# First raw-Bass version of the fused ShuffleNet-style block: grouped 1x1 convolution, depthwise 3x3, grouped 1x1 convolution, folded batch norms and residual, on hand-placed semaphores

A Trainium2 kernel in raw Bass, reviewed for correctness before it was run.

## The reference

~~~python
import numpy as np
import jax
import jax.numpy as jnp
def _softmax(x, axis=-1):
    return jax.nn.softmax(x, axis=axis)
def _gelu(x):
    return jax.nn.gelu(x, approximate=True)
def _silu(x):
    return jax.nn.silu(x)
def _sigmoid(x):
    return jax.nn.sigmoid(x)
def _layernorm(x, axis=-1, eps=1e-5):
    m = jnp.mean(x, axis=axis, keepdims=True)
    v = jnp.var(x, axis=axis, keepdims=True)
    return (x - m) / jnp.sqrt(v + eps)
def _scatter_add(tgt, idx, src, axis=0):
    return tgt.at[idx].add(src)
def _segment_sum(src, seg, n):
    return jax.ops.segment_sum(src, seg, n)
kernel_name = 'mk_conv_seq_d1_conv_nhwc512_499dba'
def setup_inputs(seed: int = 0):
    np.random.seed(seed)
    _w = jnp.asarray
    def _rec_inputs():
        import jax
        import jax.numpy as jnp
        _gk = jax.random.key(seed)
        x = -8.268e-05 + 0.9999 * jax.random.normal(jax.random.fold_in(_gk, 1), (32, 56, 56, 512), jnp.float32)
        return x
    x = _rec_inputs()
    def _L0_conv_setup():
        import jax, jax.numpy as jnp
        import numpy as np
        EPS = 0.001
        G = 8
        def bn(x, gamma, beta, mean, var):
            return gamma * (x - mean) * jax.lax.rsqrt(var + EPS) + beta
        def group_conv1x1(x, w, b):
            n, h, wd, c = x.shape
            g = w.shape[0]
            xg = x.reshape(n, h, wd, g, c // g)
            y = jnp.einsum('nhwgc,gcd->nhwgd', xg, w)
            return y.reshape(n, h, wd, -1) + b
        def channel_shuffle(x, g):
            n, h, w, c = x.shape
            return x.reshape(n, h, w, g, c // g).transpose(0, 1, 2, 4, 3).reshape(n, h, w, c)
        def depthwise3x3(x, w, b):
            c = x.shape[-1]
            y = jax.lax.conv_general_dilated(x, w, window_strides=(1, 1), padding='SAME', dimension_numbers=('NHWC', 'HWIO', 'NHWC'), feature_group_count=c)
            return y + b
        key = jax.random.key(seed)
        ks = jax.random.split(key, 4)
        N, H, W, C = (32, 56, 56, 512)
        B = C // 4
        d = {'x': jax.random.normal(ks[0], (N, H, W, C), jnp.float32), 'w1': jax.random.normal(ks[1], (G, C // G, B // G), jnp.float32) * 0.05, 'b1': jnp.zeros((B,), jnp.float32), 'dw_w': jax.random.normal(ks[2], (3, 3, 1, B), jnp.float32) * 0.05, 'dw_b': jnp.zeros((B,), jnp.float32), 'w2': jax.random.normal(ks[3], (G, B // G, C // G), jnp.float32) * 0.05, 'b2': jnp.zeros((C,), jnp.float32)}
        for i, ch in [(1, B), (2, B), (3, B), (4, C)]:
            d[f'bn{i}_g'] = jnp.ones((ch,), jnp.float32)
            d[f'bn{i}_b'] = jnp.zeros((ch,), jnp.float32)
            d[f'bn{i}_m'] = jnp.zeros((ch,), jnp.float32)
            d[f'bn{i}_v'] = jnp.ones((ch,), jnp.float32)
        return d
    _L0_conv_all = _L0_conv_setup()
    _L0_conv_in = {k: v for k, v in _L0_conv_all.items() if k in ('w1', 'b1', 'bn1_g', 'bn1_b', 'bn1_m', 'bn1_v', 'dw_w', 'dw_b', 'bn2_g', 'bn2_b', 'bn2_m', 'bn2_v', 'bn3_g', 'bn3_b', 'bn3_m', 'bn3_v', 'w2', 'b2', 'bn4_g', 'bn4_b', 'bn4_m', 'bn4_v', )}
    del _L0_conv_all
    return {
        "x": x,
        "L0_conv_w1": _L0_conv_in["w1"],
        "L0_conv_b1": _L0_conv_in["b1"],
        "L0_conv_bn1_g": _L0_conv_in["bn1_g"],
        "L0_conv_bn1_b": _L0_conv_in["bn1_b"],
        "L0_conv_bn1_m": _L0_conv_in["bn1_m"],
        "L0_conv_bn1_v": _L0_conv_in["bn1_v"],
        "L0_conv_dw_w": _L0_conv_in["dw_w"],
        "L0_conv_dw_b": _L0_conv_in["dw_b"],
        "L0_conv_bn2_g": _L0_conv_in["bn2_g"],
        "L0_conv_bn2_b": _L0_conv_in["bn2_b"],
        "L0_conv_bn2_m": _L0_conv_in["bn2_m"],
        "L0_conv_bn2_v": _L0_conv_in["bn2_v"],
        "L0_conv_bn3_g": _L0_conv_in["bn3_g"],
        "L0_conv_bn3_b": _L0_conv_in["bn3_b"],
        "L0_conv_bn3_m": _L0_conv_in["bn3_m"],
        "L0_conv_bn3_v": _L0_conv_in["bn3_v"],
        "L0_conv_w2": _L0_conv_in["w2"],
        "L0_conv_b2": _L0_conv_in["b2"],
        "L0_conv_bn4_g": _L0_conv_in["bn4_g"],
        "L0_conv_bn4_b": _L0_conv_in["bn4_b"],
        "L0_conv_bn4_m": _L0_conv_in["bn4_m"],
        "L0_conv_bn4_v": _L0_conv_in["bn4_v"],
    }
def reference(x, L0_conv_w1, L0_conv_b1, L0_conv_bn1_g, L0_conv_bn1_b, L0_conv_bn1_m, L0_conv_bn1_v, L0_conv_dw_w, L0_conv_dw_b, L0_conv_bn2_g, L0_conv_bn2_b, L0_conv_bn2_m, L0_conv_bn2_v, L0_conv_bn3_g, L0_conv_bn3_b, L0_conv_bn3_m, L0_conv_bn3_v, L0_conv_w2, L0_conv_b2, L0_conv_bn4_g, L0_conv_bn4_b, L0_conv_bn4_m, L0_conv_bn4_v):
    import jax
    import jax.numpy as jnp
    def _L0_conv_ref(x, w1, b1, bn1_g, bn1_b, bn1_m, bn1_v, dw_w, dw_b, bn2_g, bn2_b, bn2_m, bn2_v, bn3_g, bn3_b, bn3_m, bn3_v, w2, b2, bn4_g, bn4_b, bn4_m, bn4_v):
        import jax, jax.numpy as jnp
        import numpy as np
        EPS = 0.001
        G = 8
        def bn(x, gamma, beta, mean, var):
            return gamma * (x - mean) * jax.lax.rsqrt(var + EPS) + beta
        def group_conv1x1(x, w, b):
            n, h, wd, c = x.shape
            g = w.shape[0]
            xg = x.reshape(n, h, wd, g, c // g)
            y = jnp.einsum('nhwgc,gcd->nhwgd', xg, w)
            return y.reshape(n, h, wd, -1) + b
        def channel_shuffle(x, g):
            n, h, w, c = x.shape
            return x.reshape(n, h, w, g, c // g).transpose(0, 1, 2, 4, 3).reshape(n, h, w, c)
        def depthwise3x3(x, w, b):
            c = x.shape[-1]
            y = jax.lax.conv_general_dilated(x, w, window_strides=(1, 1), padding='SAME', dimension_numbers=('NHWC', 'HWIO', 'NHWC'), feature_group_count=c)
            return y + b
        h = group_conv1x1(x, w1, b1)
        h = jax.nn.relu(bn(h, bn1_g, bn1_b, bn1_m, bn1_v))
        h = channel_shuffle(h, G)
        h = bn(depthwise3x3(h, dw_w, dw_b), bn2_g, bn2_b, bn2_m, bn2_v)
        h = bn(h, bn3_g, bn3_b, bn3_m, bn3_v)
        h = bn(group_conv1x1(h, w2, b2), bn4_g, bn4_b, bn4_m, bn4_v)
        return jax.nn.relu(x + h)
    def _gn(v, G=32, eps=1e-5):
        B_, H_, W_, C_ = v.shape
        g = v.reshape(B_, H_, W_, G, C_ // G)
        m = jnp.mean(g, axis=(1, 2, 4), keepdims=True)
        s = jnp.var(g, axis=(1, 2, 4), keepdims=True)
        return ((g - m) / jnp.sqrt(s + eps)).reshape(v.shape)
    def _ln_c(v, eps=1e-6):
        m = jnp.mean(v, axis=-1, keepdims=True)
        s = jnp.var(v, axis=-1, keepdims=True)
        return (v - m) / jnp.sqrt(s + eps)
    def _ln_t(v, eps=1e-5):
        m = jnp.mean(v, axis=-1, keepdims=True)
        s = jnp.var(v, axis=-1, keepdims=True)
        return (v - m) / jnp.sqrt(s + eps)
    def _to_tokens(v):
        B_, H_, W_, C_ = v.shape
        return v.reshape(B_, H_ * W_, C_)
    def _from_tokens(t, like):
        return t.reshape(like.shape)
    x = _L0_conv_ref(x, L0_conv_w1, L0_conv_b1, L0_conv_bn1_g, L0_conv_bn1_b, L0_conv_bn1_m, L0_conv_bn1_v, L0_conv_dw_w, L0_conv_dw_b, L0_conv_bn2_g, L0_conv_bn2_b, L0_conv_bn2_m, L0_conv_bn2_v, L0_conv_bn3_g, L0_conv_bn3_b, L0_conv_bn3_m, L0_conv_bn3_v, L0_conv_w2, L0_conv_b2, L0_conv_bn4_g, L0_conv_bn4_b, L0_conv_bn4_m, L0_conv_bn4_v)
    return x
_drawn_inputs = setup_inputs
def setup_inputs(seed=0):
    import zlib
    import numpy as np
    out = dict(_drawn_inputs(seed))
    spreads = {'L0_conv_b1': (0.0, 0.8),
     'L0_conv_bn1_g': (1.0, 0.6),
     'L0_conv_bn1_b': (0.0, 0.8),
     'L0_conv_bn1_m': (0.0, 0.8),
     'L0_conv_bn1_v': (1.0, 0.6),
     'L0_conv_dw_b': (0.0, 0.373),
     'L0_conv_bn2_g': (1.0, 0.6),
     'L0_conv_bn2_b': (0.0, 0.349),
     'L0_conv_bn2_m': (0.0, 0.349),
     'L0_conv_bn2_v': (1.0, 0.6),
     'L0_conv_bn3_g': (1.0, 0.6),
     'L0_conv_bn3_b': (0.0, 0.461),
     'L0_conv_bn3_m': (0.0, 0.344),
     'L0_conv_bn3_v': (1.0, 0.6),
     'L0_conv_b2': (0.0, 0.1),
     'L0_conv_bn4_g': (1.0, 0.577),
     'L0_conv_bn4_b': (0.0, 0.1),
     'L0_conv_bn4_m': (0.0, 0.1),
     'L0_conv_bn4_v': (1.0, 0.6)}
    factors = {'L0_conv_w1': 6.776, 'L0_conv_dw_w': 5.215}
    for name, (base, spread) in spreads.items():
        noise = np.random.default_rng([zlib.crc32(name.encode()), seed]).standard_normal(out[name].shape)
        drawn = base * np.exp(spread * noise) if base else spread * noise
        out[name] = jnp.asarray(drawn.astype(out[name].dtype))
    for name, factor in factors.items():
        out[name] = (out[name] * factor).astype(out[name].dtype)
    return out
~~~

## The kernel

A first version; none has passed the check yet.

The kernel streams the image in 112 chunks of 896 pixels through a seven-slot ring. It transposes each chunk on the PE and runs the first grouped convolution as four block-diagonal matmuls. The depthwise taps are split between the PE (two diagonal matmuls) and the Vector engine (seven fused multiply-adds).
The batch norms are folded into scales and biases during setup, and the channel shuffle is absorbed by permuting parameters and `w2` rows. The residual plus bias is seeded into PSUM by the Vector engine, and the second convolution accumulates onto it. ReLU then writes back into the `x` slot, which is stored from there.

~~~python
import concourse.bass as bass
from concourse import mybir
from contextlib import ExitStack
FP32 = mybir.dt.float32
ALU = mybir.AluOpType
ACT = mybir.ActivationFunctionType
P = 128
N_IMG, H, W, C = 32, 56, 56, 512
GROUPS = 8
B = C // 4
KC = C // P
CIN, MID = C // GROUPS, B // GROUPS
EPS = 1e-3
TILES = 7
CHUNK = TILES * P
HALF_ROWS = CHUNK // W // 2
HALF = HALF_ROWS * W
HALVES_PER_IMAGE = H // HALF_ROWS
RING = 7
LOOPS = N_IMG * H * W // CHUNK // RING
LAG = 3
AHEAD = 3
T_BANKS, OUT_BANKS = 2, 3
PE_TAPS = [(-1, 0), (1, 0)]
DVE_TAPS = [(dr, dc) for dc in (-1, 1) for dr in (0, -1, 1)] + [(0, 0)]
TAP0 = 0
DW_B, G2, B2, M2, V2, G3, B3, M3, V3, C1_B, G1, B1, M1, V1 = range(9, 23)
N_PAR = 23
O_B, O_G4, O_B4, O_M4, O_V4 = range(5)
def tap_column(dr, dc):
    return TAP0 + 3 * (dr + 1) + dc + 1
def region(q, dr, dc):
    r0 = 1 if q == 0 and dr == -1 else 0
    r1 = HALF_ROWS - 1 if q == HALVES_PER_IMAGE - 1 and dr == 1 else HALF_ROWS
    return r0, r1, max(0, -dc), W - max(0, dc)
def build(nc, x, w1, w2, par_mid, par_out, out):
    x_c = x.rearrange("(t p) c -> p t c", p=P)
    out_c = out.rearrange("(t p) c -> p t c", p=P)
    ctx = ExitStack()
    with ctx:
        def sb(name, shape):
            return ctx.enter_context(nc.sbuf_tensor(name, shape, FP32))
        def pb(name):
            return ctx.enter_context(nc.psum_tensor(name, [P, 512], FP32))
        def sem(name):
            return ctx.enter_context(nc.semaphore(name))
        x_sb = sb("x_sb", [P, RING, TILES, C])
        xT = sb("xT", [P, KC, CHUNK])
        r_sb = sb("r_sb", [P, RING * CHUNK])
        s_sb = sb("s_sb", [P, RING * CHUNK])
        w1_sb = sb("w1_sb", [P, KC, 2 * MID])
        w2_sb = sb("w2_sb", [P, C])
        par = sb("par", [P, N_PAR])
        po = sb("po", [P, 5, C])
        bias_sb = sb("bias_sb", [P, C])
        ident = sb("ident", [P, P])
        diag = sb("diag", [P, len(PE_TAPS), P])
        beta_b = sb("beta_b", [P, P])
        tmp = sb("tmp", [P, 16])
        newton = sb("newton", [P, C])
        sq_in, sq_out = sb("sq_in", [P, 3 + C]), sb("sq_out", [P, 3 + C])
        t_ps = [pb(f"t_ps{i}") for i in range(T_BANKS)]
        o_ps = [pb(f"o_ps{i}") for i in range(OUT_BANKS)]
        c_ps = pb("c_ps")
        d_ps = [pb(f"d_ps{i}") for i in range(2)]
        loaded = [sem(f"loaded{i}") for i in range(RING)]
        stored = [sem(f"stored{i}") for i in range(RING)]
        params_in = sem("params_in")
        zeroed = sem("zeroed")
        ident_done = sem("ident_done")
        sqrt_in, sqrt_done = sem("sqrt_in"), sem("sqrt_done")
        prep = sem("prep")
        weights_ready = sem("weights_ready")
        beta_done = sem("beta_done")
        banks_written = sem("banks_written")
        setup_done = sem("setup_done")
        t_done = sem("t_done")
        xt_ready = sem("xt_ready")
        c1_done = sem("c1_done")
        r_ready = sem("r_ready")
        taps_done = sem("taps_done")
        dchain = sem("dchain")
        s_ready = sem("s_ready")
        seeded = sem("seeded")
        c2_done = sem("c2_done")
        out_ready = sem("out_ready")
        block = ctx.enter_context(nc.Block())
        def wait(eng, s, count):
            if not (isinstance(count, int) and count <= 0):
                eng.wait_ge(s, count)
        def out_bank(i, t):
            return (TILES * (i % RING) + t) % OUT_BANKS
        def before_in_bank(i, t):
            return next(d for d in range(1, 2 * OUT_BANKS)
                        if out_bank(i + (t - d) // TILES, (t - d) % TILES) == out_bank(i, t))
        def steps(eng, step):
            for i in range(RING):
                step(0, i)
            with eng.Fori(1, LOOPS) as loop:
                for i in range(RING):
                    step(loop, i)
            for i in range(LAG):
                step(LOOPS, i)
        def chunk_exists(loop, i, lag):
            return not isinstance(loop, int) or 0 <= RING * loop + i - lag < RING * LOOPS
        @block.sync
        def _(sp):
            sp.dma_start(par[:, :], par_mid).then_inc(params_in, 16)
            for k in range(5):
                sp.dma_start(po[:, k, :], par_out[k:k + 1, :].broadcast_to([P, C])).then_inc(params_in, 16)
            sp.wait_ge(zeroed, 2)
            w1_g = w1.rearrange("(k e) c m -> e c k m", e=2)
            for e in range(2):
                sp.dma_start(w1_sb[e * CIN:(e + 1) * CIN, :, e * MID:(e + 1) * MID], w1_g[e]).then_inc(params_in, 16)
            for j in range(MID):
                sp.dma_start(w2_sb[j:j + MID * (GROUPS - 1) + 1:MID, CIN * (j // 2):CIN * (j // 2 + 1)],
                             w2[j // 2, GROUPS * (j % 2):GROUPS * (j % 2 + 1), :]).then_inc(params_in, 16)
            def load(loop, i):
                g = loop * RING + i
                sp.dma_start(x_sb[:, i % RING], x_c[:, bass.ds(g * TILES, TILES), :]).then_inc(loaded[i % RING], 16)
            for i in range(RING - 1):
                load(0, i)
            def step(loop, i):
                if chunk_exists(loop, i, LAG):
                    g = loop * RING + i - LAG
                    sp.wait_ge(out_ready, (g + 1) * TILES)
                    slot = (i - LAG) % RING
                    sp.dma_start(out_c[:, bass.ds(g * TILES, TILES), :], x_sb[:, slot]).then_inc(stored[slot], 16)
                if chunk_exists(loop, i, -AHEAD) and not (isinstance(loop, int) and RING * loop + i + AHEAD < RING - 1):
                    ahead = i + AHEAD
                    slot = ahead % RING
                    g = loop * RING + ahead
                    wait(sp, stored[slot], 16 * (loop + ahead // RING))
                    sp.dma_start(x_sb[:, slot], x_c[:, bass.ds(g * TILES, TILES), :]).then_inc(loaded[slot], 16)
            for i in range(RING):
                step(0, i)
            with sp.Fori(1, LOOPS - 1) as loop:
                for i in range(RING):
                    step(loop, i)
            for i in range(RING + LAG):
                step(LOOPS - 1 + i // RING, i % RING)
            for slot in range(RING):
                sp.wait_ge(stored[slot], 16 * LOOPS)
        @block.gpsimd
        def _(pool):
            pool.memset(w1_sb[:, :, :], 0.0).then_inc(zeroed, 1)
            pool.memset(w2_sb[:, :], 0.0).then_inc(zeroed, 1)
            pool.memset(ident[:, :], 0.0).then_inc(ident_done, 1)
            pool.wait_ge(ident_done, 1)
            pool.affine_select(out=ident[:, :], in_=ident[:, :], compare_op=ALU.not_equal, fill=1.0, base=0,
                               pattern=[[-1, P]], channel_multiplier=1).then_inc(ident_done, 1)
        @block.scalar
        def _(act):
            act.wait_ge(sqrt_in, 1)
            nc.scalar.activation(sq_out[:, :], sq_in[:, :], ACT.Sqrt).then_inc(sqrt_done, 1)
            act.wait_ge(setup_done, 1)
            def copy_xt(loop, i, t):
                act.wait_ge(t_done, (loop * RING + i) * TILES + t + 1)
                nc.scalar.copy(xT[:, :, t * P:(t + 1) * P],
                               t_ps[t % T_BANKS][:, :].rearrange("p (k m) -> p k m", k=KC)).then_inc(xt_ready, 1)
            def relu_r(loop, i, e):
                n = (loop * RING + i) * 2 + e
                act.wait_ge(c1_done, n + 1)
                at = ((2 * i + e) % (2 * RING)) * HALF
                nc.scalar.activation(r_sb[:, at:at + HALF], c_ps[:, 0:HALF], ACT.Relu, bias=tmp[:, 15:16],
                                     scale=tmp[:, 14:15]).then_inc(r_ready, 1)
            def relu_out(loop, i, t):
                act.wait_ge(c2_done, (loop * RING + i) * TILES + t + 1)
                nc.scalar.activation(x_sb[:, i % RING, t], o_ps[out_bank(i, t)][:, :], ACT.Relu).then_inc(out_ready, 1)
            def step(loop, i):
                for t in range(TILES):
                    if chunk_exists(loop, i, 0):
                        copy_xt(loop, i, t)
                    if chunk_exists(loop, i, LAG):
                        relu_out(loop, i - LAG, t)
                    if t == 0 and chunk_exists(loop, i, 1):
                        relu_r(loop, i - 1, 1)
                    if t == 4 and chunk_exists(loop, i, 0):
                        relu_r(loop, i, 0)
            steps(act, step)
        @block.vector
        def _(dve):
            count = [0]
            def then(ins):
                count[0] += 1
                ins.then_inc(prep, 1)
                dve.wait_ge(prep, count[0])
            def col(c):
                return par[:, c:c + 1]
            def tcol(c):
                return tmp[:, c:c + 1]
            dve.wait_ge(params_in, 16 * (1 + 5 + 2 + MID))
            for k, v in enumerate((V1, V2, V3)):
                then(nc.vector.tensor_scalar(sq_in[:, k:k + 1], col(v), EPS, None, ALU.add))
            nc.vector.tensor_scalar(sq_in[:, 3:3 + C], po[:, O_V4, :], EPS, None, ALU.add).then_inc(sqrt_in, 1)
            dve.wait_ge(sqrt_done, 1)
            then(nc.vector.reciprocal(sq_out[:, :], sq_out[:, :]))
            full = [(sq_in[:, 0:3], sq_out[:, 0:3], newton[:, 0:3]), (sq_in[:, 3:3 + C], sq_out[:, 3:3 + C], newton[:, :])]
            for _ in range(2):
                for v, y, n in full:
                    then(nc.vector.tensor_tensor(n, y, y, ALU.mult))
                    then(nc.vector.tensor_tensor(n, n, v, ALU.mult))
                    then(nc.vector.tensor_scalar(n, n, -0.5, 1.5, ALU.mult, ALU.add))
                    then(nc.vector.tensor_tensor(y, y, n, ALU.mult))
            inv1, inv2, inv3, inv4 = sq_out[:, 0:1], sq_out[:, 1:2], sq_out[:, 2:3], sq_out[:, 3:3 + C]
            then(nc.vector.tensor_tensor(tcol(14), col(G1), inv1, ALU.mult))
            then(nc.vector.tensor_tensor(tcol(0), col(C1_B), col(M1), ALU.subtract))
            then(nc.vector.scalar_tensor_tensor(tcol(15), tcol(0), tcol(14), col(B1), ALU.mult, ALU.add))
            then(nc.vector.tensor_tensor(tcol(1), col(G2), inv2, ALU.mult))
            then(nc.vector.tensor_tensor(tcol(2), col(G3), inv3, ALU.mult))
            then(nc.vector.tensor_tensor(tcol(3), tcol(1), tcol(2), ALU.mult))
            then(nc.vector.tensor_tensor(tcol(4), col(DW_B), col(M2), ALU.subtract))
            then(nc.vector.scalar_tensor_tensor(tcol(5), tcol(4), tcol(1), col(B2), ALU.mult, ALU.add))
            then(nc.vector.tensor_tensor(tcol(6), tcol(5), col(M3), ALU.subtract))
            then(nc.vector.scalar_tensor_tensor(tcol(7), tcol(6), tcol(2), col(B3), ALU.mult, ALU.add))
            then(nc.vector.tensor_scalar(par[:, TAP0:TAP0 + 9], par[:, TAP0:TAP0 + 9], tcol(3), None, ALU.mult))
            then(nc.vector.tensor_tensor(newton[:, :], po[:, O_G4, :], inv4, ALU.mult))
            then(nc.vector.tensor_tensor(w2_sb[:, :], w2_sb[:, :], newton[:, :], ALU.mult))
            then(nc.vector.tensor_tensor(bias_sb[:, :], po[:, O_B, :], po[:, O_M4, :], ALU.subtract))
            then(nc.vector.tensor_tensor(bias_sb[:, :], bias_sb[:, :], newton[:, :], ALU.mult))
            then(nc.vector.tensor_tensor(bias_sb[:, :], bias_sb[:, :], po[:, O_B4, :], ALU.add))
            dve.wait_ge(ident_done, 2)
            for k, (dr, dc) in enumerate(PE_TAPS):
                then(nc.vector.tensor_scalar(diag[:, k], ident[:, :], col(tap_column(dr, dc)), None, ALU.mult))
            then(nc.vector.memset(beta_b[:, :], 1.0))
            nc.vector.tensor_scalar(beta_b[:, :], beta_b[:, :], tcol(7), None, ALU.mult).then_inc(weights_ready, 1)
            dve.wait_ge(banks_written, OUT_BANKS)
            nc.vector.tensor_tensor(bias_sb[:, :], bias_sb[:, :], o_ps[0][:, :], ALU.add).then_inc(setup_done, 1)
            dve.wait_ge(setup_done, 1)
            def seed(loop, i, t):
                before = (loop * RING + i) * TILES + t - before_in_bank(i, t)
                wait(dve, out_ready, before + 1)
                nc.vector.tensor_tensor(o_ps[out_bank(i, t)][:, :], x_sb[:, i % RING, t], bias_sb[:, :],
                                        ALU.add).then_inc(seeded, 1)
            def tap(loop, h, k):
                q = h % HALVES_PER_IMAGE
                n = loop * 2 * RING + h
                base = (h % (2 * RING)) * HALF
                dr, dc = DVE_TAPS[k]
                r0, r1, c0, c1 = region(q, dr, dc)
                if k == 0:
                    dve.wait_ge(taps_done, n + 1)
                else:
                    dve.wait_ge(dchain, (len(DVE_TAPS) - 1) * n + k)
                acc = d_ps[h % 2][:, 0:HALF].rearrange("p (r c) -> p r c", c=W)[:, r0:r1, c0:c1]
                at = base + (r0 + dr) * W
                src = r_sb[:, at:at + (r1 - r0) * W].rearrange("p (r c) -> p r c", c=W)[:, :, c0 + dc:c1 + dc]
                weight = par[:, tap_column(dr, dc):tap_column(dr, dc) + 1]
                if k < len(DVE_TAPS) - 1:
                    nc.vector.scalar_tensor_tensor(acc, src, weight, acc, ALU.mult, ALU.add).then_inc(dchain, 1)
                else:
                    s3 = s_sb[:, base:base + HALF].rearrange("p (r c) -> p r c", c=W)
                    nc.vector.scalar_tensor_tensor(s3, src, weight, acc, ALU.mult, ALU.add).then_inc(s_ready, 1)
            def step(loop, i):
                work = [(h, k) for h, lag in ((2 * i - 3, 2), (2 * i - 2, 1)) if chunk_exists(loop, i, lag)
                        for k in range(len(DVE_TAPS))]
                for t in range(TILES):
                    if chunk_exists(loop, i, LAG):
                        seed(loop, i - LAG, t)
                    for h, k in work[2 * t:2 * t + 2]:
                        tap(loop, h, k)
                assert len(work) <= 2 * TILES
            steps(dve, step)
        @block.tensor
        def _(pe):
            pe.wait_ge(weights_ready, 1)
            for k in range(OUT_BANKS):
                nc.tensor.matmul(o_ps[k][:, :], beta_b[:, :], w2_sb[:, :], start=True, stop=True).then_inc(banks_written, 1)
            pe.wait_ge(setup_done, 1)
            def transpose_tile(loop, i, t):
                if t == 0:
                    pe.wait_ge(loaded[i % RING], 16 * (loop + 1))
                n = (loop * RING + i) * TILES + t
                wait(pe, xt_ready, n - (T_BANKS - 1) if t else n)
                for k in range(KC):
                    last = nc.tensor.transpose(t_ps[t % T_BANKS][:, k * P:(k + 1) * P],
                                               x_sb[:, i % RING, t, k * P:(k + 1) * P], ident[:, :])
                last.then_inc(t_done, 1)
            def conv1(loop, i, e):
                n = (loop * RING + i) * 2 + e
                pe.wait_ge(xt_ready, (loop * RING + i) * TILES + (TILES if e else TILES // 2 + 1))
                wait(pe, r_ready, n)
                for k in range(KC):
                    last = nc.tensor.matmul(c_ps[2 * MID * k:2 * MID * (k + 1), 0:HALF], w1_sb[:, k],
                                            xT[:, k, e * HALF:(e + 1) * HALF], start=True, stop=True)
                last.then_inc(c1_done, 1)
            def pe_taps(loop, h):
                q = h % HALVES_PER_IMAGE
                n = loop * 2 * RING + h
                base = (h % (2 * RING)) * HALF
                wait(pe, s_ready, n - 1)
                pe.wait_ge(r_ready, n + (1 if q == HALVES_PER_IMAGE - 1 else 2))
                order = PE_TAPS if q else PE_TAPS[::-1]
                for m, (dr, dc) in enumerate(order):
                    r0, r1, _, _ = region(q, dr, dc)
                    last = nc.tensor.matmul(d_ps[h % 2][:, r0 * W:r1 * W], diag[:, PE_TAPS.index((dr, dc))],
                                            r_sb[:, base + (r0 + dr) * W:base + (r1 + dr) * W],
                                            start=m == 0, stop=m == len(order) - 1)
                last.then_inc(taps_done, 1)
            def conv2(loop, i, t):
                n = loop * RING + i
                pe.wait_ge(s_ready, n * 2 + (1 if (t + 1) * P <= HALF else 2))
                pe.wait_ge(seeded, n * TILES + t + 1)
                at = (i % RING) * CHUNK + t * P
                nc.tensor.matmul(o_ps[out_bank(i, t)][:, :], s_sb[:, at:at + P], w2_sb[:, :], start=False, stop=True,
                                 skip_group_check=True).then_inc(c2_done, 1)
            def step(loop, i):
                for t in range(TILES):
                    if chunk_exists(loop, i, 0):
                        transpose_tile(loop, i, t)
                    if chunk_exists(loop, i, LAG):
                        conv2(loop, i - LAG, t)
                    if t == 0 and chunk_exists(loop, i, 1):
                        conv1(loop, i - 1, 1)
                    if t == 1 and chunk_exists(loop, i, 1):
                        pe_taps(loop, 2 * i - 2)
                    if t == 4 and chunk_exists(loop, i, 0):
                        conv1(loop, i, 0)
                    if t == 6 and chunk_exists(loop, i, 1):
                        pe_taps(loop, 2 * i - 1)
            steps(pe, step)
INPUTS = ["x", "L0_conv_w1", "L0_conv_w2", "par_mid", "par_out"]
def kernel(x, L0_conv_w1, L0_conv_b1, L0_conv_bn1_g, L0_conv_bn1_b, L0_conv_bn1_m, L0_conv_bn1_v, L0_conv_dw_w,
           L0_conv_dw_b, L0_conv_bn2_g, L0_conv_bn2_b, L0_conv_bn2_m, L0_conv_bn2_v, L0_conv_bn3_g, L0_conv_bn3_b,
           L0_conv_bn3_m, L0_conv_bn3_v, L0_conv_w2, L0_conv_b2, L0_conv_bn4_g, L0_conv_bn4_b, L0_conv_bn4_m,
           L0_conv_bn4_v):
    import numpy as np
    from concourse import bacc
    from concourse.bass_utils import run_bass_kernel_spmd
    shuffled = [np.asarray(a).reshape(-1, B) for a in (
        L0_conv_dw_w, L0_conv_dw_b, L0_conv_bn2_g, L0_conv_bn2_b, L0_conv_bn2_m, L0_conv_bn2_v,
        L0_conv_bn3_g, L0_conv_bn3_b, L0_conv_bn3_m, L0_conv_bn3_v)]
    plain = [np.asarray(a).reshape(1, B) for a in (
        L0_conv_b1, L0_conv_bn1_g, L0_conv_bn1_b, L0_conv_bn1_m, L0_conv_bn1_v)]
    after = np.concatenate(shuffled)
    after = after.reshape(-1, MID, GROUPS).transpose(0, 2, 1).reshape(-1, B)
    par_mid = np.ascontiguousarray(np.concatenate([after] + plain).T)
    par_out = np.stack([np.asarray(a) for a in (
        L0_conv_b2, L0_conv_bn4_g, L0_conv_bn4_b, L0_conv_bn4_m, L0_conv_bn4_v)])
    arrays = {
        "x": np.ascontiguousarray(np.asarray(x).reshape(N_IMG * H * W, C)),
        "L0_conv_w1": np.ascontiguousarray(L0_conv_w1),
        "L0_conv_w2": np.ascontiguousarray(L0_conv_w2),
        "par_mid": par_mid,
        "par_out": par_out,
    }
    nc = bacc.Bacc("TRN2", target_bir_lowering=False, num_devices=1)
    args = [nc.dram_tensor(name, arrays[name].shape, FP32, kind="ExternalInput").ap() for name in INPUTS]
    out = nc.dram_tensor("out", (N_IMG * H * W, C), FP32, kind="ExternalOutput").ap()
    build(nc, *args, out)
    result = run_bass_kernel_spmd(nc, [arrays], core_ids=[0])
    return result.results[0]["out"].reshape(N_IMG, H, W, C)
~~~

## The check

The check is the build for the chip, then a run in the instruction-level simulator with its race detector on. The run must end, and the outputs must be finite and agree with the reference within bounds. The ways it can end:

A. it passes
B. a data race: two accesses to the same memory (SBUF, PSUM or DRAM) that nothing orders, a PSUM bank conflict among them
C. a semaphore race: a wait that different increments can meet, or an increment or clear that is not ordered with a wait and can change what the wait sees
D. deadlock or hang: instructions wait on each other for ever, whether the build finds the cycle, the simulator stops, or the run times out
E. NaN or inf turns up in an output or on the way
F. wrong values: finite, but they differ from the reference by more than the check allows
G. a read of memory that was never written or still holds another tile's data, or an access out of bounds
H. the build refuses the kernel: no space, an operand or instruction that the hardware rules do not allow, or a check of the builder such as low-precision accumulation
I. the chip stops the program with an error

## The review, before the run

G denotes the global chunk, `7*loop+i`.

**Seeded PSUM accumulation.** `conv2` uses `start=False` on data written by `seed`. The Trainium skill's PSUM page says Vector writes leave the written-bits alone and a matmul adds where they are set. The setup matmuls `o_ps[k] ... start=True` cover all 128 partitions and 512 columns of the three banks. No later `start=True` touches those banks, so the bits stay set.

**Output bank rotation.** There are 49 tiles per loop and 49 % 3 = 1, so bank 0 repeats across the loop edge. `before_in_bank` gives 1 for (0,0), 4 for (0,1) and (0,2), and 3 otherwise. The `out_ready` waits match those distances. Negative `i` is reduced by `i % RING`.

**x_sb.**
- Only the PE waits on `loaded`. The DVE `seed` of chunk G-3 follows its own `taps_done` wait for half 2G-4, which the PE issued after waiting for load G-1.
- `relu_out` follows `c2_done`, which follows `seeded`.
- The store waits `(g + 1) * TILES`; the reload waits `stored`. Each slot is stored 16 times, and the last wait is 16*16.

**xT (single buffer).** `copy_xt(G,0)` overwrites columns 0–127, and `relu_r(G-1,0)` has already waited for their reader. `relu_r(G-1,1)` sits before `copy_xt(G,1)`, so tiles 3–6 are protected. `conv1` half 0 needs tiles 0–3 and waits for 4. Concurrent copies touch disjoint strided columns.

**t_ps.** With seven tiles, tiles 6 and 0 share a bank. The wait is `n` at t=0 and `n-1` otherwise, which is sufficient.

**c_ps and d_ps.** `conv1` waits `r_ready >= n`. `pe_taps` waits `s_ready >= n-1`, so the last reader of `d_ps[h%2]` is finished.

**dchain.** There are six increments per half. Tap k waits `6n+k`, and the last tap signals `s_ready`. Halves run in order: 2G-3, then 2G-2.

**r_sb and s_sb rings.** Fourteen halves make exactly two images, so no tap crosses the wrap. When half 2G is written, `relu_out(G-3,4)` has already implied that taps through half 2G-5 are done; only 2G-13 is needed. `s_sb` reuse is ordered through `out_ready`.

**Deadlock.** `pe_taps(2G-2)` at t=1 needs `relu_r(G-1,1)` at t=0 and half 2G-4 from the previous DVE step. `pe_taps(2G-1)` at t=6 needs half 2G-3, done by DVE at t=3, and `relu_r(G,0)` at t=4. The tail also closes: half 223 has q=6 and needs only `r_ready` 224. SP loads three chunks ahead of the step. No cycle was found.

**Semaphores.** `params_in` has 24 DMAs and the wait is 16*24. Each of the other counters has one producing engine, or one transfer in flight per slot.

**Layout.** Partition g*16+j corresponds to shuffled channel j*8+g. The parameter transpose agrees. So does the `w2` row, group j//2, row 8*(j%2)+g. Edge regions in `region` give zero padding. For q=0 the tap order is reversed so that the starting matmul covers the full half.

**Numerics.** Everything is fp32. Sqrt plus reciprocal is refined by two Newton steps. The folded biases match the reference algebra.

**Space.** SBUF holds about 188,000 bytes per partition. PSUM uses exactly eight banks.

**Least trust.** Three places rest on tool rules rather than on the code's logic.
- `conv1` writes at PSUM partition 96. The Trainium skill's tensor-engine page lists 0/32/64/96 as valid column tiles.
- The edge halves in `pe_taps` start a group on 448 columns and stop it on 392, without `skip_group_check`.
- The `w2_sb` DMAs step partitions by 16 and interleave. They are disjoint only if the race detector compares exact footprints.

Chances: A 62%, B 9%, C 3%, D 6%, E 1%, F 4%, G 3%, H 11%, I 1%.
Forecast: A

## The result

The version passed the check.

## Why

The build accepted the kernel, the run ended, the race detector reported nothing, and the values were within bounds. No earlier try and no run with a part left out is shown. The reasons below therefore come from the code, and every slip named is not run.

**Output banks.** There are 49 tiles per trip and three banks. Position (6,6) gives 48 % 3 = 0 and the next trip's (0,0) also gives bank 0, so two successive tiles share a bank. `before_in_bank` searches for the true distance (1, 4, 4, then 3), and `seed` waits `out_ready` for exactly that tile. A fixed distance of 3 would let the seed at (0,0) touch bank 0 while `relu_out` of the tile before may still read it.

**Seeded accumulation.** `conv2` uses `start=False`, so it adds only where the written-bits are set. The setup loop `for k in range(OUT_BANKS)` writes all 128 partitions and 512 columns of each bank with `start=True`, and no later starting matmul enters those banks. Computing the bias product in one bank only would leave the bits of the other two to whatever came before.

**xT, one buffer.** `copy_xt(G,0)` writes columns 0–127 of each `k` while `conv1(G-1,1)` may still read columns 448–895. The ranges are disjoint. `relu_r(G-1,1)` stands in ACT's order before `copy_xt(G,1)` and waits for that matmul, so later copies are safe. Moving this `relu_r` behind `copy_xt(G,3)` would hang at chunk 1: `pe_taps` of half 0 waits for `r_ready` 2, which this `relu_r` gives, and stands on the PE before the transpose that `copy_xt(1,3)` waits for.

**t_ps.** Tiles 6 and 0 both use bank 0. The line `n - (T_BANKS - 1) if t else n` tightens the wait at `t == 0`. Without the special case, tile 6's copy could be unfinished.

**Depthwise halves.** `wait(pe, s_ready, n - 1)` means half n-2, the last user of `d_ps[h % 2]`, is finished. `r_ready` is awaited to `n + 2`, because the half below supplies the row for `dr = 1`. The last half of an image needs only `n + 1`. The seven Vector taps inherit this through `taps_done`. Each tap after the first waits `6n + k` on `dchain`, so the read-modify-write of `acc` is ordered.

**Rings.** Fourteen halves are two whole images, so no neighbour row crosses the wrap. `r_sb` and `s_sb` are rewritten many halves after their last reader, a fact carried by `c2_done` and `out_ready`. Each `x_sb` slot has one load in flight, and a reload waits for the store on `stored[slot]`.

**Setup.** `then` puts a wait behind each dependent Vector step. The last write into `sq_in` signals `sqrt_in`, and the three before it were already waited for on `prep`. `params_in` is awaited at its full total, 16·24, so no partial sum can satisfy it.

**Numbers.** Two Newton steps correct 1/sqrt against the variance plus `EPS` itself, so the error of Sqrt hardly matters. The parameter permutation and the `w2` rows agree on partition `g*16+j`.

**What the evidence does not settle.** One pass does not show which waits are spare or how near the output came to the bounds. It does not show whether the reversed tap order at `q == 0`, or `skip_group_check`, was needed. It shows no false report for the interleaved `w2_sb` loads or the strided `xT` accesses, but it does not state the detector's rule.

## On a chip

No run on a chip is shown, so speed, the real overlap of the engines and the Sqrt table's actual error remain open. By the Trainium skill's PSUM page, Vector writes leave the written-bits alone on trn2 and matmul writes set them, which supports the seeded `conv2` there, though this kernel was not measured.

## The review in hindsight

The forecast was right. The deciding step was counting the bank rotation, "49 % 3 = 1, so bank 0 repeats across the loop edge", and checking `before_in_bank` against it, together with tracing the single `xT` buffer through ACT's program order. The half counts for `pe_taps` and the tail were also worked out and close.

The three places given least trust were partition 96, the 448/392-column group and the interleaved `w2_sb` loads. All were accepted. Nothing shown says which rule made the second legal.

One real gap is the setup phase, which was almost untraced. The review counted `params_in` but did not follow the `then` chain, nor the hand-off in which `sqrt_in` is raised only by the last of four writes to `sq_in`. Nor did it follow the path from the Pool memsets through `zeroed`, the loads and `weights_ready` to the PE. All three close in the code, but a pass was forecast without showing it. The concern about exact footprints was attached to `w2_sb` alone, while `conv1` beside `copy_xt` depends on the same thing.

## What to carry to other kernels

When tiles rotate over a number of buffers that does not divide the tiles per loop trip, work out the reuse distance of each position at the trip's edge and check that the wait there matches it; some are shorter, and some may be longer. For a single buffer, find the instruction in the writer's own order that already waited for the last reader, and compare exact column ranges for any overlap that remains. Before trusting `start=False` on a Vector-written seed, find the matmul that set the written-bits over the whole bank, and check that no later starting matmul or transpose enters that bank.
